# A change to a kernel

A Trainium2 kernel in Tile for eight cores. Each change is traced through the code before it is run; then its result is given, and at the end why.

## The inputs

From the reference program:

~~~python
kernel_name = 'mk_pixart_seq_d1_seqx_r4_4d4d7d'
~~~

The reference program's inputs, by name, type and shape, before any split over the cores:

~~~text
x: bfloat16 [4, 1024, 256]
cond_1024: bfloat16 [4, 256]
ctx_768: bfloat16 [4, 77, 192]
L0_xcond_ln1_w: bfloat16 [256]
L0_xcond_ln1_b: bfloat16 [256]
L0_xcond_g1_w: bfloat16 [256, 256]
L0_xcond_g1_b: bfloat16 [256]
L0_xcond_b1_w: bfloat16 [256, 256]
L0_xcond_b1_b: bfloat16 [256]
L0_xcond_ln2_w: bfloat16 [256]
L0_xcond_ln2_b: bfloat16 [256]
L0_xcond_g2_w: bfloat16 [256, 256]
L0_xcond_g2_b: bfloat16 [256]
L0_xcond_b2_w: bfloat16 [256, 256]
L0_xcond_b2_b: bfloat16 [256]
L0_xcond_sa_wq: bfloat16 [256, 1024]
L0_xcond_sa_wkv: bfloat16 [256, 2048]
L0_xcond_sa_wo: bfloat16 [1024, 256]
L0_xcond_sa_bo: bfloat16 [256]
L0_xcond_ca_lnc_w: bfloat16 [192]
L0_xcond_ca_lnc_b: bfloat16 [192]
L0_xcond_ca_wq: bfloat16 [256, 1024]
L0_xcond_ca_wkv: bfloat16 [192, 2048]
L0_xcond_ca_wo: bfloat16 [1024, 256]
L0_xcond_ca_bo: bfloat16 [256]
L0_xcond_ff_w1: bfloat16 [256, 1024]
L0_xcond_ff_b1: bfloat16 [1024]
L0_xcond_ff_w2: bfloat16 [1024, 256]
L0_xcond_ff_b2: bfloat16 [256]
~~~

## The kernel

This version passes the check below. Parts that the changes do not touch are left out, as marked.

~~~python
import contextlib
import ml_dtypes
import numpy as np
import concourse.bass as bass
import concourse.tile as tile
from concourse import mybir
from concourse.replica_groups import get_cc_xor_peer_info
F32 = mybir.dt.float32
BF = mybir.dt.bfloat16
FH = mybir.dt.float16
AF = mybir.ActivationFunctionType
ALU = mybir.AluOpType
PSUM = bass.MemoryType.PSUM
P_ = "L0_xcond_"
NT = 1024
MC = 77
GROUPS = [list(range(8))]
SHIFT = -64.0
def input_shard_spec():
    pair = ("core_a", "core_b")
    return {
        "x": (pair, None, None),
        "cond_1024": (pair, None),
        "ctx_768": (pair, None, None),
        P_ + "sa_wq": (None, "hbm"),
        P_ + "sa_wo": ("hbm", None),
    }
def _tables():
    inv = 1.0 / 10000.0 ** (np.arange(0, 64, 2, dtype=np.float64) / 64)
    ang = np.arange(NT, dtype=np.float64)[:, None] * inv[None, :]
    return np.sin(ang).T, np.cos(ang).T
def _tok_order(t):
    return np.ascontiguousarray(t.reshape(32, 2, 128, 4).transpose(0, 1, 3, 2).reshape(32, 1024))
class Step:
    def __init__(self, fn, pe, posts, deps, acc, S, group, last, late):
        self.late = late
        self.fn, self.pe, self.posts, self.deps = fn, pe, posts, deps
        self.acc, self.S, self.group, self.last = acc, S, group, last
        self.done = False
        self.pe_end = self.ready = 0.0
class Order:
    HOP = 0.12
    def __init__(self):
        self.t = 0.0
        self.free = {"D": 0.0, "A": 0.0, "G": 0.0}
        self.accs = [[0.0], [0.0]]
        self.Ss = [[0.0], [0.0], [0.0]]
        self.n_acc = 2
        self.idle = None
        self.units, self.fill = [], []
        self.log = []
    def add(self, fn, pe=0.0, posts=(), deps=(), acc=0, S=0, group=None, last=True, unit=False, late=False):
        st = Step(fn, pe, [p if isinstance(p, list) else [(p,)] for p in posts], list(deps), acc, S, group, last, late)
        (self.units if unit else self.fill).append(st)
        return st
    def start(self, st):
        t = self.t
        for d in st.deps:
            d, after_pe = d if isinstance(d, tuple) else (d, False)
            if not d.done:
                return None
            t = max(t, (d.pe_end if after_pe else d.ready) + self.HOP)
        for objs, k in ((self.accs, st.acc), (self.Ss, st.S)):
            n = self.n_acc if objs is self.accs else 3
            for o in objs[len(objs) - n:len(objs) - n + k]:
                if o[0] is None:
                    return None
                t = max(t, o[0] + 0.06)
        if st.posts and not st.S:
            t = max(t, min(self.free[alt[0][0]] for alt in st.posts[0]) - 1.2 - st.pe)
        return t
    def emit(self, st, t):
# ... lines 73 to 89 left out
        at = end + self.HOP
        for i, alts in enumerate(st.posts):
# ... lines 92 to 101 left out
            for j, (e, c) in enumerate(alt):
# ... lines 103 to 110 left out
                at += self.HOP
        st.pe_end, st.ready, st.done = end, at, True
        self.log.append((t, end, at))
        st.fn(*[p for p, a in zip(picks, st.posts) if len(a) > 1])
    def run_units(self):
        while self.units or any(st.group and not st.last for st in self.fill):
            self.step(lambda st: not st.late if self.units else bool(st.group))
    def run_rest(self):
        while self.fill:
            self.step(lambda st: True)
    def step(self, ok):
        if self.units:
            t = self.start(self.units[0])
            if t is not None and t <= self.t + 0.2:
                return self.emit(self.units.pop(0), t)
        best = None
        for st in self.fill:
            t = self.start(st) if ok(st) else None
            if t is None:
                continue
            if best is None or t < best[0] - 0.05:
                best = (t, st)
            if t <= self.t + 0.02:
                break
        if self.units:
            t = self.start(self.units[0])
            if t is not None and (best is None or t <= best[0]):
                return self.emit(self.units.pop(0), t)
        assert best is not None, "no step can start"
        self.fill.remove(best[1])
        self.emit(best[1], best[0])
class Chunk:
    def __init__(self, name, t0, n):
        self.name, self.t0, self.n = name, t0, n
        self.nt = n // 128
        self.per = 512 // n
def kernel(tc, ins, outs):
# ... lines 148 to 151 left out
    own0 = h * 512
    par0 = (1 - h) * 512
    sin_np, cos_np = _tables()
    tab_np = np.concatenate([np.tile(_tok_order(cos_np), (4, 1)), np.tile(_tok_order(sin_np), (4, 1))], 0)
    tab_d = nc.inline_tensor(tab_np.astype(np.float16), name="rope_tab")
    ck = np.concatenate([np.tile(cos_np[:, :MC], (4, 1)), np.tile(sin_np[:, :MC], (4, 1))], 1)
# ... lines 158 to 160 left out
    def G(n):
        return ins[P_ + n]
    with contextlib.ExitStack() as st:
        sb = st.enter_context(tc.tile_pool(name="sb", bufs=1))
        wk = st.enter_context(tc.tile_pool(name="wk", bufs=2))
        banks = contextlib.ExitStack()
        ps = banks.enter_context(tc.tile_pool(name="ps", bufs=3, space=PSUM))
        pa = banks.enter_context(tc.tile_pool(name="pa", bufs=2, space=PSUM))
        xt = sb.tile([128, 8, 256], BF, name="xt")
        x3 = ins["x"][0]
        sm = sb.tile([32, 128], BF, name="sm")
        nc.vector.memset(sm[:], 0.0)
        eps = sb.tile([128, 1], F32, name="eps")
        nc.vector.memset(eps[:], 1e-5)
        sm2 = sb.tile([32, 128], BF, name="sm2")
        nc.vector.memset(sm2[:], 0.0)
        gw = {n: sb.tile([128, 2, 256], BF, name=n) for n in ("g1_w", "b1_w", "g2_w", "b2_w")}
        def ld(eng, t, src):
            eng.dma_start(t, src.rearrange("(k p) m -> p k m", p=src.shape[0] // t.shape[1]))
        def ld_row(eng, t, r, k, src, w=128):
            eng.dma_start(t[r:r + k, 0:w], src.rearrange("(a b) -> a b", b=w))
        nc.sync.dma_start(xt[:, 0:4, :], x3[bass.ds(par0, 512), :].rearrange("(p j) d -> p j d", j=4))
        identh = sb.tile([128, 128], FH, name="identh")
        identb = sb.tile([128, 128], BF, name="identb")
# ... lines 185 to 193 left out
        nc.scalar.preload_act_table_set("natural_log_exp_and_others")
        nc.sync.dma_start(xt[:, 4:8, :], x3[bass.ds(own0, 512), :].rearrange("(p j) d -> p j d", j=4))
        wkv = sb.tile([128, 2, 2, 512], BF, name="wkv")
        nc.sync.dma_start(wkv[:, 0, :, :], G("sa_wkv")[:, bass.ds(own0, 512)].rearrange("(k p) m -> p k m", p=128))
        wq = sb.tile([128, 2, 512], BF, name="wq")
        ld(nc.sync, wq[:], G("sa_wq"))
        tab = sb.tile([128, 2, 1024], FH, name="tab", tag="tab")
        td = tab_d[:, :].rearrange("(t p) n -> p t n", p=128)
        nc.sync.dma_start(tab[:, :, 0:512], td[:, :, bass.ds(par0, 512)])
        nc.sync.dma_start(tab[:, :, 512:1024], td[:, :, bass.ds(own0, 512)])
        nc.sync.dma_start(wkv[:, 1, :, :], G("sa_wkv")[:, bass.ds(own0 + 1024, 512)].rearrange("(k p) m -> p k m", p=128))
        ctx = sb.tile([MC, 192], BF, name="ctx")
        nc.sync.dma_start(ctx[:], ins["ctx_768"][0])
        ckt = sb.tile([128, 2, MC], F32, name="ckt")
        nc.sync.dma_start(ckt[:], ck_d[:, :].rearrange("p (t n) -> p t n", t=2))
        cwkv = sb.tile([128, 4096], BF, name="cwkv", tag="cwkv")[0:96, :].rearrange("p (k m) -> p k m", k=2)
        ld(nc.sync, cwkv, G("ca_wkv"))
        wo = sb.tile([128, 4, 256], BF, name="wo")
        ld(nc.sync, wo[:], G("sa_wo"))
        ld(nc.sync, gw["g2_w"][:], G("g2_w"))
        ld(nc.sync, gw["b2_w"][:], G("b2_w"))
        cwq = sb.tile([128, 2, 1024], BF, name="cwq")
        ld(nc.sync, cwq[:], G("ca_wq"))
        cwo = sb.tile([128, 8, 256], BF, name="cwo")
        ld(nc.sync, cwo[:], G("ca_wo"))
        w1 = sb.tile([128, 2, 1024], BF, name="w1")
        ld(nc.sync, w1[:], G("ff_w1"))
        w2 = sb.tile([128, 8, 256], BF, name="w2")
# ... lines 222 to 226 left out
        bo = sb.tile([128, 3, 256], BF, name="bo")
        for i, n in enumerate(("sa_bo", "ca_bo", "ff_b2")):
            nc.sync.dma_start(bo[:, i, :], G(n).rearrange("(a b) -> a b", a=1).broadcast_to([128, 256]))
        V = sb.tile([128, 4160], BF, name="V", tag="V")[:].rearrange("p (t h d) -> p t h d", t=8, h=8)
        nc.gpsimd.memset(V[:, :, :, 64:65], 1.0)
        V2 = sb.tile([MC, 16, 65], BF, name="V2")
        nc.gpsimd.memset(V2[:, :, 64:65], 1.0)
        pools = {"acc": pa}
        def acc(name="acc"):
            return pools["acc"].tile([128, 512], F32, name=name, tag="acc")
        def acc16(dt, name="acch"):
            return pools["acc"].tile([128, 1024], dt, name=name, tag="acc")
        def wide(name="S"):
            return ps.tile([128, 2, 512], F32, name=name, tag="S")
        def adaln_params(i, smx, smT, gn, bn, wcol, bcol, gcol):
# ... lines 242 to 247 left out
            T = sb.tile([128, 4], F32, name=f"T{i}")
            A = sb.tile([128, 2], F32, name=f"A{i}")
            B = sb.tile([128, 2], F32, name=f"B{i}")
# ... lines 251 to 255 left out
        def small_T(smx, name):
            pt = acc16(BF)
            nc.tensor.transpose(pt[:, 0:32], smx[:, :], identb[0:32, 0:32])
            t = sb.tile([128, 32], F32, name=name)
            nc.vector.tensor_copy(t[:], pt[:, 0:32])
            return t, pt
        def ln_stats(stat_srcs, np_=128, defer=False):
            n = len(stat_srcs)
            stt = wk.tile([128, 4, 6], F32, name="stt")
            mv = wk.tile([128, 4, 2], F32, name="mv", bufs=4)
            rs = wk.tile([128, 4], F32, name="rs", bufs=4)
            for j, t in enumerate(stat_srcs):
                nc.vector.bn_stats(stt[:np_, j, :], t)
                nc.vector.bn_aggr(mv[:np_, j, :], stt[:np_, j, :])
            return (mv, rs) if defer else ln_rs(n, mv, rs, np_)
        def ln_rs(n, mv, rs, np_=128):
            nc.scalar.activation(rs[:np_, :n], mv[:np_, 0:n, 1], AF.Ln, bias=eps[:np_])
            nc.scalar.activation(rs[:np_, :n], rs[:np_, :n], AF.Exp, scale=-0.5)
            return mv, rs
        def ln_z(tiles, mv, rs, np_=128):
            d = tiles[0].shape[-1]
            z = wk.tile([128, 4, 256], FH, name="z")
            for j, t in enumerate(tiles):
                nc.vector.tensor_scalar(z[:np_, j, :d], t, mv[:np_, j, 0:1], rs[:np_, j:j + 1],
                                        ALU.subtract, ALU.mult)
            return z
        def ln_T(z, n, yT, AB, n0, act=(0, 1)):
            A, B = AB
            ps2 = [acc16(FH, "yTp") for _ in range(2)]
            for j in range(n):
                for m in range(2):
                    nc.tensor.transpose(ps2[m][:, j * 128:(j + 1) * 128], z[:, j, m * 128:(m + 1) * 128], identh[:])
            for m in range(2):
                o = yT[:, m, n0:n0 + n * 128]
                i_ = ps2[m][:, 0:n * 128]
                if act[m]:
                    nc.scalar.activation(o, i_, AF.Identity, scale=A[:, m:m + 1], bias=B[:, m:m + 1])
                else:
                    nc.vector.tensor_scalar(o, i_, A[:, m:m + 1], B[:, m:m + 1], ALU.mult, ALU.add)
        def mm2(dst, w, c, yt, n0, n):
            for k in range(2):
                nc.tensor.matmul(dst, w[:, k, c], yt[:, k, n0:n0 + n], start=(k == 0), stop=(k == 1))
        def rope_tiles():
            return (wk.tile([128, 2, 512], FH, name="mc"), wk.tile([128, 2, 512], FH, name="ms"))
        def rope_add(dst, mc, ms, sl, eng):
            eng[0].tensor_tensor(dst[:, 0, :], mc[:, 0, sl], ms[:, 1, sl], ALU.subtract)
            eng[1].tensor_tensor(dst[:, 1, :], ms[:, 0, sl], mc[:, 1, sl], ALU.add)
        yT = sb.tile([128, 2, 1024], FH, name="yT", tag="yT")
        KT = [sb.tile([128, 2, 1024], FH, name=f"KT{g}", tag=f"KT{g}") for g in range(2)]
        QT = {}
        VP = (nc.vector, nc.gpsimd)
        PP = (nc.gpsimd, nc.gpsimd)
        last_rope = []
        def rope_steps(w, col0, n0, n, dst, deps, fast=False):
            box = []
            deps = list(deps) + last_rope[-2:-1]
            tabs = tab[:, :, n0:n0 + n]
            def half(e):
                if e == 0:
                    box.extend(rope_tiles())
                p = acc("pE")
                mm2(p[:, :n], w, slice(col0 + e, col0 + 256, 2), yT, n0, n)
                for m_, ti in zip(box, (0, 1)):
                    nc.vector.tensor_tensor(m_[:, e, :n], p[:, :n], tabs[:, ti, :], ALU.mult)
                if e == 1:
                    rope_add(dst(), *box, slice(0, n), (nc.vector if fast else nc.gpsimd, nc.gpsimd))
            def both():
                box.extend(rope_tiles())
                p = acc("pEO")
                pv_ = p[:].rearrange("p (e n) -> p e n", e=2)
                for e in range(2):
                    mm2(pv_[:, e, :], w, slice(col0 + e, col0 + 256, 2), yT, n0, n)
                for m_, ti in zip(box, (0, 1)):
                    nc.vector.tensor_tensor(m_[:, :, :n], pv_, tabs[:, ti, :].unsqueeze(1).broadcast_to([128, 2, n]), ALU.mult)
                rope_add(dst(), *box, slice(0, n), (nc.gpsimd, nc.gpsimd))
# ... lines 331 to 337 left out
        def k_steps(g, c, deps, fast=False):
            return rope_steps(wkv[:, 0], g * 256, c * 512, 512, lambda: KT[g][:, :, c * 512:(c + 1) * 512], deps, fast)
        def q_steps(g, ck, deps):
            def dst():
                QT[g, ck.name] = sb.tile([128, 2, ck.n], FH, name=f"QT{g}{ck.name}")
                return QT[g, ck.name]
            return rope_steps(wq, g * 256, ck.t0 * 128, ck.n, dst, deps)
        def v_proj(t):
            p = acc("pV")
            for k in range(2):
                nc.tensor.matmul(p[:], yT[:, k, t * 128:(t + 1) * 128], wkv[:, 1, k, :], start=(k == 0), stop=(k == 1))
            nc.vector.tensor_copy(V[:, t, :, 0:64], p[:].rearrange("p (h d) -> p h d", d=64))
        R1 = sb.tile([128, 8, 8], F32, name="R1")
        R2 = sb.tile([128, 4, 16], F32, name="R2")
        class Unit:
            def __init__(self, ck, g, kts, Pt):
                self.ck, self.g, self.kts, self.Pt = ck, g, kts, Pt
            def __call__(self):
                n = self.ck.n
                S = [wide() for _ in range(2)]
# ... lines 358 to 364 left out
                for a in range(2):
                    pt_ = wk.tile([128, 2, 512], BF, name="P", tag=f"P{a}", bufs=PBUFS[a])
# ... lines 367 to 369 left out
        def pv_norm(p, slots_q, slots_h, Obv, rv):
            ns = slots_q * slots_h
            v = p[:, 0:ns * 65].rearrange("p (q h e) -> p q h e", q=slots_q, h=slots_h)
            nc.vector.reciprocal(rv, v[:, :, :, 64])
            nc.vector.tensor_tensor(Obv, v[:, :, :, 0:64], rv.unsqueeze(3).broadcast_to([128, slots_q, slots_h, 64]), ALU.mult)
# ... lines 375 to 389 left out
        def pv_steps(ck, g, Pt, deps):
            out_ = []
            for i0 in range(0, 4, ck.per):
                box, group, prev = [], [], []
                for sl in range(4):
                    L_ = sl == 3
                    st_ = O.add(lambda i0=i0, sl=sl, box=box: pv_atom(ck, g, Pt, i0, sl, box), .3,
                                [("D", .6)] if L_ else [], list(deps) + prev, acc=1 if sl == 0 else 0, group=group, last=L_)
                    prev = [(st_, True)]
                    out_.append(st_)
            return out_
        def copy(o, i_, act):
            if act:
                nc.scalar.copy(o, i_)
            else:
                nc.vector.tensor_copy(o, i_)
        def o_T(Ob, OT, qt, nm, act=False):
            p = acc16(BF, "OTp")
            for m in range(nm):
                nc.tensor.transpose(p[:, m * 128:(m + 1) * 128], Ob[:, qt, m * 128:(m + 1) * 128], identb[:])
            copy(OT[:, :, qt * 128:(qt + 1) * 128], p[:, 0:nm * 128].rearrange("p (m t) -> p m t", m=nm), act)
        def out_proj(OTs, nm, w, qt):
            p = acc("pW")
            for m in range(nm):
                nc.tensor.matmul(p[:, 0:256], OTs[:, m, qt * 128:(qt + 1) * 128], w[:, m, :], start=(m == 0), stop=(m == nm - 1))
            return p
        shift = SHIFT
        C0 = Chunk("p", 0, 512)
        OWN = [Chunk("a", 4, 256), Chunk("b", 6, 256)]
        OB = {c.name: sb.tile([128, c.nt, 512], BF, name=f"Ob{c.name}", tag=f"ob_{c.name}") for c in [C0] + OWN}
        OT = {c.name: sb.tile([128, 4, c.n], BF, name=f"OT{c.name}", tag=f"ot_{c.name}") for c in [C0] + OWN}
        part = sb.tile([128, 4, 256], BF, name="part")
        recv = sb.tile([128, 4, 256], BF, name="recv")
        K2 = sb.tile([128, 4, 3, MC], FH, name="K2")
        xr = sb.tile([128, 4, 256], F32, name="xr", tag="res")
        x1b = sb.tile([128, 4, 256], F32, name="x1_bias")
        cT = sb.tile([96, 2, MC], FH, name="cT")
        cst = []
        def ctx_stats():
            cst.append(ln_stats([ctx[:]], MC, defer=True))
        def ctx_rs():
            cst.append(ln_rs(1, *cst[0], MC))
        def ctx_T():
            zc = ln_z([ctx[:]], *cst[1], MC)
            pc = acc16(FH, "pc")
            for m in range(2):
                nc.tensor.transpose(pc[:96, m * 128:m * 128 + MC], zc[:MC, 0, m * 96:(m + 1) * 96], identh[:MC, :MC])
            for m in range(2):
                nc.vector.tensor_scalar(cT[:, m, :], pc[:96, m * 128:m * 128 + MC], smT2[:96, 16 + m:17 + m],
                                        smT2[:96, 18 + m:19 + m], ALU.mult, ALU.add)
        def ctx_k(g):
            p = acc("pK2")
            pv_ = p[:, 0:2 * MC].rearrange("p (e n) -> p e n", e=2)
            for e in range(2):
                mm2(pv_[:, e, :], cwkv, slice(g * 256 + e, g * 256 + 256, 2), cT, 0, MC)
            mc, ms = rope_tiles()
            for m_, ti in ((mc, 0), (ms, 1)):
                nc.vector.tensor_tensor(m_[:, :, :MC], pv_, ckt[:, ti, :].unsqueeze(1).broadcast_to([128, 2, MC]), ALU.mult)
            rope_add(K2[:, g, 0:2, :], mc, ms, slice(0, MC), (nc.gpsimd, nc.gpsimd))
            nc.gpsimd.tensor_scalar(K2[:, g, 2, :], K2[:, g, 0, :], -1.0, 0.0, ALU.mult, ALU.add)
        def ctx_v(g):
            p = acc("pV2")
            for k in range(2):
                nc.tensor.matmul(p[:MC, :], cT[:, k, :], cwkv[:, k, 1024 + g * 512:1024 + (g + 1) * 512],
                                 start=(k == 0), stop=(k == 1))
            nc.vector.tensor_copy(V2[:, g * 8:(g + 1) * 8, 0:64], p[:MC, :].rearrange("p (h d) -> p h d", d=64))
        POOL = [mybir.EngineType.Pool]
        def peer_send(cc, sem, dst, src, arm, rank_xor):
            pi = get_cc_xor_peer_info(arm.logical, rank_xor)
            cc.remote_dma(dst, src, remote_sem=sem, pid=pi.peer_pid, routing_id=pi.peer_routing_id,
                          dma_engine_mask=pi.peer_dma_mask)
        def arrivals(arm, rank_xor):
            return bin(get_cc_xor_peer_info(arm.logical ^ rank_xor, rank_xor).peer_dma_mask).count("1")
        def send_partial():
            flat = [t[:].rearrange("p a b -> p (a b)") for t in (recv, part)]
            with tc.collective(replica_groups=GROUPS, shared_outs=[flat[0]], sems=1) as cc:
                for arm in tc.SwitchCoreId(POOL, n=128):
                    peer_send(cc, cc.sems[0], *flat, arm, 1)
                    cc.wait_inc(cc.sems[0], arrivals(arm, 1), acquire=[flat[0]])
        EV = {}
        def ev_alloc(t0, tag, size):
            t = sb.tile([128, size], BF, name=f"every{t0}", tag=tag)[:, 0:4096].rearrange("p (t r f) -> p t r f", t=2, r=8)
            nc.gpsimd.memset(t[:, :, 1:8, :], 0.0)
            for i in range(2):
                EV[t0 + i] = t[:, i]
        def out_piece(cc, t):
            ev, sem = EV[t], cc.sems[t]
            for arm in tc.SwitchCoreId(POOL, n=128):
                r = arm.logical % 8
                if r:
                    peer_send(cc, sem, ev[:, r, :], ev[:, 0, :], arm, r)
                else:
                    cc.wait_entry_barrier(synchronizes=[])
                    cc.wait_inc(sem, sum(arrivals(arm, x) for x in range(1, 8)), acquire=[ev[:, 1:8, :]])
            nc.sync.dma_start(out.rearrange("b (r p j) d -> p (b r) j d", r=2, j=4)[:, :, t, :], ev)
        X1, X2, Y2, Y3, HT = {}, {}, {}, {}, {}
        class CA:
            def __init__(self, ck):
                self.ck, self.q4, self.P, self.Ob = ck, {}, {}, None
            def proj(self, g, act):
                n0 = self.ck.t0 * 128
                p = acc("pQ")
                pv = p[:].rearrange("p (e n) -> p e n", e=2)
                for e in range(2):
                    mm2(pv[:, e, :], cwq, slice(g * 256 + e, g * 256 + 256, 2), Y2[self.ck.name], 0, 256)
                q4 = wk.tile([128, 2, 2, 256], FH, name="q4", bufs=4)
                tb = tab[:, :, n0:n0 + 256].unsqueeze(2).broadcast_to([128, 2, 2, 256])
                if act:
                    qs = wk.tile([128, 2, 512], FH, name="qs2", tag="qs")[:, :, 0:256]
                    nc.scalar.copy(qs, pv)
                    nc.gpsimd.tensor_tensor(q4[:], qs.unsqueeze(1).broadcast_to([128, 2, 2, 256]), tb, ALU.mult)
                else:
                    nc.vector.tensor_tensor(q4[:], pv.unsqueeze(1).broadcast_to([128, 2, 2, 256]), tb, ALU.mult)
                self.q4[g] = q4
            def unit(self, u):
                S = [acc("S2") for _ in range(4)]
# ... lines 506 to 513 left out
                for i in range(4):
                    pt_ = wk.tile([128, 512], BF, name="PC", tag="PC", bufs=8)
                    nc.scalar.activation(pt_[:MC], S[i][:MC], AF.Exp, scale=0.125)
                    self.P[u, i] = pt_
            def pv(self, u, i):
                p = acc("pO2")
                for qt in range(2):
                    for gi in range(2):
                        sl = qt * 2 + gi
                        c0 = gi * 256 + qt * 128
                        nc.tensor.matmul(p[:, sl * 65:sl * 65 + 65], self.P[u, i][:MC, c0:c0 + 128],
                                         V2[:, 8 * u + 4 * gi + i, :], start=True, stop=True)
                t0 = self.ck.t0 - 4
                if self.Ob is None:
                    self.Ob = sb.tile([128, self.ck.nt, 1024], BF, name=f"Ob2{self.ck.name}", tag={"a": "KT0", "b": "KT1"}[self.ck.name])
                hh = slice(8 * u + i, 8 * u + i + 5, 4)
                pv_norm(p, 2, 2, self.Ob[:].rearrange("p q (h d) -> p q h d", d=64)[:, :, hh, :], R2[:, t0:t0 + 2, hh])
            def outT(self, qt, act):
                if qt == 0:
                    self.OT = sb.tile([128, 8, self.ck.n], BF, name=f"OT2{self.ck.name}")
                o_T(self.Ob, self.OT, qt, 8, act)
            def outW(self, qt):
                ck = self.ck
                if qt == 0:
                    X2[ck.name] = sb.tile([128, ck.nt, 256], BF, name=f"x2{ck.name}")
                p = out_proj(self.OT, 8, cwo, qt)
                nc.vector.tensor_tensor(X2[ck.name][:, qt, :], p[:, 0:256], x1b[:, ck.t0 - 4 + qt, :], ALU.add)
        def saT(ck, qt, act):
            o_T(OB[ck.name], OT[ck.name], qt, 4, act)
        def saW(ck, qt):
            if qt == 0:
                X1[ck.name] = sb.tile([128, ck.nt, 256], BF, name=f"x1{ck.name}")
            p = out_proj(OT[ck.name], 4, wo, qt)
            nc.vector.tensor_tensor(X1[ck.name][:, qt, :], p[:, 0:256], xr[:, ck.t0 - 4 + qt, :], ALU.add)
        def plus_bias(dst, src, i):
            nc.gpsimd.tensor_tensor(dst, src, bo[:, i, :].unsqueeze(1).broadcast_to(list(src.shape)), ALU.add)
        hT = {}
        def ffn1(ck, m0):
            if m0 == 0:
                hT[ck.name] = sb.tile([128, 8, 256], BF, name=f"hT{ck.name}", tag={"a": "ob_p", "b": "ot_p"}[ck.name])
            p = acc("pH")
            for i in range(2):
                mm2(p[:, i * 256:i * 256 + 256], w1, slice((m0 + i) * 128, (m0 + i + 1) * 128), Y3[ck.name], 0, 256)
            for i in range(2):
                m = m0 + i
                nc.scalar.activation(hT[ck.name][:, m, :], p[:, i * 256:i * 256 + 256], AF.Gelu, bias=smT2[:, 8 + m:9 + m])
        def ffn2(ck, qt):
            t = ck.t0 - 4 + qt
            p = acc("pF")
            for m in range(8):
                nc.tensor.matmul(p[:, 0:256], hT[ck.name][:, m, qt * 128:(qt + 1) * 128], w2[:, m, :], start=(m == 0), stop=(m == 7))
            nc.vector.tensor_tensor(EV[t][:, 0, :], p[:, 0:256], x2b[0][:, t, :], ALU.add)
        x2b = []
        A, B = OWN
        O = Order()
        PBUFS = (11, 14)
        def part_T(qt, act=0):
            o_T(OB["p"], OT["p"], qt, 4, act)
        def part_W(qt, act=0):
            p = out_proj(OT["p"], 4, wo, qt)
            copy(part[:, qt, :], p[:, 0:256], act)
        ALL = {mybir.EngineType.PE, mybir.EngineType.Activation, mybir.EngineType.DVE, mybir.EngineType.Pool}
        with tc.manual_schedule(engines=ALL):
            pd = wide("pd")
            def spin(n, w=256):
                for _ in range(n):
                    nc.tensor.matmul(pd[:, 0, 0:w], xt[:, 0, 0:128], xt[:, 0, 0:w], start=True, stop=True)
            def stats(t, j0, n):
                for j in range(j0, j0 + n):
                    nc.vector.bn_stats(t[0][:, j, :], xt[:, t[3] + j, :])
                    nc.vector.bn_aggr(t[1][:, j, :], t[0][:, j, :])
            def stat_tiles(c):
                return (wk.tile([128, 4, 6], F32, name="stt"), wk.tile([128, 4, 2], F32, name="mv", bufs=4),
                        wk.tile([128, 4], F32, name="rs", bufs=4), c)
# ... lines 588 to 590 left out
            condT = sb.tile([128, 2], BF, name="condT")
# ... lines 592 to 603 left out
            QT[0, "p"] = sb.tile([128, 2, 512], FH, name="QT0p")
# ... lines 605 to 612 left out
            qs = wk.tile([128, 2, 512], FH, name="qs", tag="qs")
            ks = wk.tile([128, 2, 512], FH, name="ks", tag="qs")
            for e in range(2):
                nc.scalar.copy(qs[:, e, :], pQ[e])
            def products(ms_, src, sl, n):
                for m_, ti in zip(ms_, (0, 1)):
                    nc.vector.tensor_tensor(m_[:, :, 0:n], src, tab[:, ti, sl].unsqueeze(1).broadcast_to([128, 2, n]), ALU.mult)
# ... lines 620 to 640 left out
            def norm_chain(key, srcs, n, dstf, AB, n0, deps, table=()):
                bx = {}
                def stat(j):
                    if j == 0:
                        bx["stt"] = wk.tile([128, 4, 6], F32, name="stt")
                        bx["mv"] = wk.tile([128, 4, 2], F32, name="mv", bufs=4)
                        bx["rs"] = wk.tile([128, 4], F32, name="rs", bufs=4)
                    nc.vector.bn_stats(bx["stt"][:, j, :], srcs(j))
                    nc.vector.bn_aggr(bx["mv"][:, j, :], bx["stt"][:, j, :])
                def rs():
                    ln_rs(n, bx["mv"], bx["rs"])
                def zz():
                    bx["z"] = ln_z([srcs(j) for j in range(n)], bx["mv"], bx["rs"])
                def tt(a0, a1):
                    ln_T(bx["z"], n, dstf(), AB(), n0, (a0, a1))
# ... lines 656 to 673 left out
            PT, U, PV = {}, {}, {}
# ... lines 675 to 700 left out
            FLEX_T = [[(("D", .35),), (("A", .5),)]]
            FLEX_W = [[(("D", .35),), (("A", .5),)]]
# ... lines 703 to 706 left out
            smT2 = sb.tile([128, 32], F32, name="smT2")
            AB2 = []
            def small2():
                p2 = acc16(BF)
                nc.tensor.transpose(p2[:, 0:32], sm2[:, :], identb[0:32, 0:32])
                nc.vector.tensor_copy(smT2[:], p2[:, 0:32])
            pT = [O.add(lambda a, qt=qt: part_T(qt, a), .3, FLEX_T, PV["p", 0] + PV["p", 1], acc=1) for qt in range(4)]
            pW = [O.add(lambda a, qt=qt: part_W(qt, a), .55, FLEX_W, [pT[qt]], acc=1) for qt in range(4)]
            snd = O.add(send_partial, 0, [("G", 1.0)], pW)
            got = O.add(lambda: None, 0, [("G", .01)], [snd])
            qdep[0, "b"] = [q_steps(0, B, [y1])]
            qdep[1, "b"] = [q_steps(1, B, [y1])]
# ... lines 719 to 738 left out
            def sa_out(ck):
                T = [O.add(lambda a, qt=qt: saT(ck, qt, a), .3, FLEX_T, PV[ck.name, 0] + PV[ck.name, 1], acc=1) for qt in range(2)]
                W = [O.add(lambda qt=qt: saW(ck, qt), .55, [("D", .4)], [T[qt], xrs[OWN.index(ck)]], acc=1) for qt in range(2)]
                t0 = ck.t0 - 4
                O.add(lambda: plus_bias(x1b[:, t0:t0 + 2, :], X1[ck.name][:], 1), 0, [("G", 1.2)], W)
                return W, O.fill[-1]
            def y2_of(ck, w):
                def dst():
                    Y2[ck.name] = sb.tile([128, 2, ck.n], FH, name=f"y2{ck.name}")
                    return Y2[ck.name]
                return norm_chain("y2", lambda j: X1[ck.name][:, j, :], 2, dst, lambda: AB1, 0, w)
            def ca_steps(ca_, y2, xb_, prev):
                ck = ca_.ck
                pj, un, pvl = [], [], []
                for u in range(2):
                    for g in (2 * u, 2 * u + 1):
                        dd = [y2] + ([(prev["un"][u], True)] if prev else [])
                        pj.append(O.add(lambda a, g=g: ca_.proj(g, a), .55, [[(("D", 1.2),), (("A", .5), ("G", 2.3))]], dd, acc=1))
                    dd = ck_ + pj[-2:] + ([(x, True) for x in prev["pv"][4 * u:4 * u + 4]] if prev else [])
                    un.append(O.add(lambda u=u: ca_.unit(u), 1.2, [("A", .5)] * 4, dd, acc=4, late=True))
                    for i in range(4):
                        pvl.append(O.add(lambda u=u, i=i: ca_.pv(u, i), .14, [("D", .6)],
                                         [un[u]] + cv + [(x, True) for x in allu], acc=1, late=True))
                T = [O.add(lambda a, qt=qt: ca_.outT(qt, a), .5, [[(("D", .6),), (("A", .9),)]], pvl, acc=1) for qt in range(2)]
                W = [O.add(lambda qt=qt: ca_.outW(qt), 1.1, [("D", .4)], [T[qt], xb_], acc=1) for qt in range(2)]
                return {"un": un, "pv": pvl, "W": W}
            def y3_of(ck, w, table=()):
                def dst():
                    Y3[ck.name] = sb.tile([128, 2, 256], FH, name=f"y3{ck.name}")
                    return Y3[ck.name]
                return norm_chain("y3", lambda j: X2[ck.name][:, j, :], 2, dst, lambda: AB2[0], 0, w, table)
            def table(name, deps):
                return O.add(lambda: nc.scalar.preload_act_table_set(name), 0, [("A", 1.3)], deps)
            def x2b_step(ck, w):
                t0 = ck.t0 - 4
                def f():
                    if not x2b:
                        x2b.append(sb.tile([128, 4, 256], F32, name="x2_bias", tag="res"))
                    plus_bias(x2b[0][:, t0:t0 + 2, :], X2[ck.name][:], 2)
                return O.add(f, 0, [("G", 1.2)], w + [(x, True) for x in saws])
            def ffn_steps(ck, y3, tb, xb_, more=()):
                f1 = [O.add(lambda m=m: ffn1(ck, m), .55, [("A", .62)], [y3, tb], acc=1) for m in range(0, 8, 2)]
                f2 = []
                for qt in range(2):
                    f2.append(O.add(lambda qt=qt: ffn2(ck, qt), 1.1, [("D", .4)], f1 + [xb_], acc=1))
                    O.add(lambda t=ck.t0 - 4 + qt: out_piece(cc[0], t), 0, [("G", 1.5)], [f2[-1], opened])
                return f1, f2
# ... lines 786 to 792 left out
            opened = O.add(lambda: cc.append(st.enter_context(tc.collective(
                replica_groups=GROUPS, shared_outs=[EV[t][:, 1:8, :] for t in range(4)], sems=4, stream="gather"))),
                0, [("G", .5)], [ev0, ev1])
            yB, _ = y2_of(B, wB)
            dA = ca_steps(caA, yA, xA, None)
            x2A = x2b_step(A, dA["W"])
            y3A, rsA = y3_of(A, dA["W"])
            dB = ca_steps(caB, yB, xB, dA)
            tb1 = table("gelu_and_others", [(x, True) for x in dB["un"]] + [(rsA, True)])
            fA, gA = ffn_steps(A, y3A, tb1, x2A)
            tb2 = table("natural_log_exp_and_others", [(x, True) for x in fA])
            x2B = x2b_step(B, dB["W"])
            y3B, rsB = y3_of(B, dB["W"], [tb2])
            tb3 = table("gelu_and_others", [(rsB, True)])
# ... lines 807 to 813 left out
            pools["acc"] = st.enter_context(tc.tile_pool(name="pt", bufs=7, space=PSUM, reuse_waits="tile"))
            pd2 = st.enter_context(tc.tile_pool(name="pd", bufs=1, space=PSUM, reuse_waits="tile"))
            pd = pd2.tile([128, 2, 256], F32, name="pd2")
            O.n_acc = 7
            O.accs = [[O.t + 1.0] for _ in range(7)]
            O.idle = spin
            O.run_rest()
~~~

## The check

Each version is built for the chip and then run in the instruction-level simulator with its race detector on. The run must end, and the outputs must be finite and agree with the reference within bounds. A version can fail by a data race, a semaphore race, a deadlock, NaN or inf, wrong values, a read of memory that it has not written, or a refusal by the build. The simulator fills memory that was never written with NaN and refuses most reads of bytes that still belong to an earlier tile. Tile gives a tile its slot at its first write; tiles of one tag take their slots in the order in which the code first writes them, while other ready work may be reordered; a deadlock over slots is found when the kernel is built.

## Change 1, to the kernel above

~~~diff
--- before.py
+++ after.py
@@ -16,14 +16,13 @@
 MC = 77
 GROUPS = [list(range(8))]
 SHIFT = -64.0
+R_MIN, R_MAX = 1e-37, 1e26
 def input_shard_spec():
     pair = ("core_a", "core_b")
     return {
         "x": (pair, None, None),
         "cond_1024": (pair, None),
         "ctx_768": (pair, None, None),
-        P_ + "sa_wq": (None, "hbm"),
-        P_ + "sa_wo": ("hbm", None),
     }
 def _tables():
     inv = 1.0 / 10000.0 ** (np.arange(0, 64, 2, dtype=np.float64) / 64)
@@ -34,6 +33,7 @@
 class Step:
     def __init__(self, fn, pe, posts, deps, acc, S, group, last, late):
         self.late = late
+        self.phase = 0
         self.fn, self.pe, self.posts, self.deps = fn, pe, posts, deps
         self.acc, self.S, self.group, self.last = acc, S, group, last
         self.done = False
@@ -46,11 +46,13 @@
         self.accs = [[0.0], [0.0]]
         self.Ss = [[0.0], [0.0], [0.0]]
         self.n_acc = 2
+        self.phase = 0
         self.idle = None
         self.units, self.fill = [], []
         self.log = []
     def add(self, fn, pe=0.0, posts=(), deps=(), acc=0, S=0, group=None, last=True, unit=False, late=False):
         st = Step(fn, pe, [p if isinstance(p, list) else [(p,)] for p in posts], list(deps), acc, S, group, last, late)
+        st.phase = self.phase
         (self.units if unit else self.fill).append(st)
         return st
     def start(self, st):
@@ -114,10 +116,10 @@
         st.fn(*[p for p, a in zip(picks, st.posts) if len(a) > 1])
     def run_units(self):
         while self.units or any(st.group and not st.last for st in self.fill):
-            self.step(lambda st: not st.late if self.units else bool(st.group))
-    def run_rest(self):
-        while self.fill:
-            self.step(lambda st: True)
+            self.step(lambda st: not st.late and st.phase == 0 if self.units else bool(st.group))
+    def run_rest(self, phase):
+        while any(st.phase <= phase for st in self.fill):
+            self.step(lambda st: st.phase <= phase)
     def step(self, ok):
         if self.units:
             t = self.start(self.units[0])
@@ -196,7 +198,7 @@
         wkv = sb.tile([128, 2, 2, 512], BF, name="wkv")
         nc.sync.dma_start(wkv[:, 0, :, :], G("sa_wkv")[:, bass.ds(own0, 512)].rearrange("(k p) m -> p k m", p=128))
         wq = sb.tile([128, 2, 512], BF, name="wq")
-        ld(nc.sync, wq[:], G("sa_wq"))
+        ld(nc.sync, wq[:], G("sa_wq")[:, bass.ds(own0, 512)])
         tab = sb.tile([128, 2, 1024], FH, name="tab", tag="tab")
         td = tab_d[:, :].rearrange("(t p) n -> p t n", p=128)
         nc.sync.dma_start(tab[:, :, 0:512], td[:, :, bass.ds(par0, 512)])
@@ -209,7 +211,7 @@
         cwkv = sb.tile([128, 4096], BF, name="cwkv", tag="cwkv")[0:96, :].rearrange("p (k m) -> p k m", k=2)
         ld(nc.sync, cwkv, G("ca_wkv"))
         wo = sb.tile([128, 4, 256], BF, name="wo")
-        ld(nc.sync, wo[:], G("sa_wo"))
+        ld(nc.sync, wo[:], G("sa_wo")[bass.ds(own0, 512), :])
         ld(nc.sync, gw["g2_w"][:], G("g2_w"))
         ld(nc.sync, gw["b2_w"][:], G("b2_w"))
         cwq = sb.tile([128, 2, 1024], BF, name="cwq")
@@ -418,8 +420,9 @@
         OWN = [Chunk("a", 4, 256), Chunk("b", 6, 256)]
         OB = {c.name: sb.tile([128, c.nt, 512], BF, name=f"Ob{c.name}", tag=f"ob_{c.name}") for c in [C0] + OWN}
         OT = {c.name: sb.tile([128, 4, c.n], BF, name=f"OT{c.name}", tag=f"ot_{c.name}") for c in [C0] + OWN}
-        part = sb.tile([128, 4, 256], BF, name="part")
-        recv = sb.tile([128, 4, 256], BF, name="recv")
+        part_t = sb.tile([128, 1026], BF, name="part")
+        recv_t = sb.tile([128, 1026], BF, name="recv")
+        part, recv = [t[:, 0:1024].rearrange("p (a b) -> p a b", a=4) for t in (part_t, recv_t)]
         K2 = sb.tile([128, 4, 3, MC], FH, name="K2")
         xr = sb.tile([128, 4, 256], F32, name="xr", tag="res")
         x1b = sb.tile([128, 4, 256], F32, name="x1_bias")
@@ -461,7 +464,7 @@
         def arrivals(arm, rank_xor):
             return bin(get_cc_xor_peer_info(arm.logical ^ rank_xor, rank_xor).peer_dma_mask).count("1")
         def send_partial():
-            flat = [t[:].rearrange("p a b -> p (a b)") for t in (recv, part)]
+            flat = [recv_t[:], part_t[:]]
             with tc.collective(replica_groups=GROUPS, shared_outs=[flat[0]], sems=1) as cc:
                 for arm in tc.SwitchCoreId(POOL, n=128):
                     peer_send(cc, cc.sems[0], *flat, arm, 1)
@@ -564,6 +567,133 @@
                 nc.tensor.matmul(p[:, 0:256], hT[ck.name][:, m, qt * 128:(qt + 1) * 128], w2[:, m, :], start=(m == 0), stop=(m == 7))
             nc.vector.tensor_tensor(EV[t][:, 0, :], p[:, 0:256], x2b[0][:, t, :], ALU.add)
         x2b = []
+        flags = sb.tile([128, 4], BF, name="flags")
+        ones = sb.tile([128, 1], BF, name="ones")
+        nc.gpsimd.memset(ones[:], 1.0)
+        nc.gpsimd.memset(part_t[:, 1024:1026], 0.0)
+        flag_i = sb.tile([1, 1], mybir.dt.int32, name="flag_i")
+        def out_of_range(R, dst):
+            a, b = R.shape[1], R.shape[2]
+            c = wk.tile([128, 4, 8], F32, name="chk", bufs=1)[:].rearrange("p a b -> p (a b)")[:, 0:a * b].rearrange("p (a b) -> p a b", a=a)
+            nc.vector.tensor_scalar(c, R, R_MIN, R_MAX, ALU.max, ALU.min)
+            nc.vector.tensor_tensor(c, c, R, ALU.not_equal)
+            n = wk.tile([128, 1], F32, name="chkn", bufs=1)
+            nc.vector.reduce_sum(n[:], c, axis=mybir.AxisListType.XY)
+            nc.vector.tensor_copy(dst, n[:])
+        def sum_flags():
+            p = acc("pflag")
+            nc.tensor.matmul(p[0:1, 0:4], ones[:], flags[:], start=True, stop=True)
+            n = wk.tile([1, 1], F32, name="chks", bufs=1)
+            nc.vector.reduce_sum(n[:], p[0:1, 0:4], axis=mybir.AxisListType.X)
+            nc.vector.tensor_scalar(flag_i[:], n[:], 1.0, 0.0, ALU.min, ALU.add)
+        def softmax_rows(srcs, n, P):
+            mx = wk.tile([128, 4], F32, name="mx")
+            ls = wk.tile([128, 4], F32, name="ls")
+            k = len(srcs)
+            for j, p in enumerate(srcs):
+                nc.vector.reduce_max(mx[:, j:j + 1], p, axis=mybir.AxisListType.X)
+            nc.vector.reduce_max(mx[:, 2:3], mx[:, 0:k], axis=mybir.AxisListType.X)
+            nc.vector.tensor_scalar(mx[:, 3:4], mx[:, 2:3], -0.125, 0.0, ALU.mult, ALU.add)
+            for j, p in enumerate(srcs):
+                nc.scalar.activation(P[:, j * n:(j + 1) * n], p, AF.Exp, scale=0.125, bias=mx[:, 3:4], accum_out=ls[:, j:j + 1])
+            nc.vector.reduce_sum(ls[:, 2:3], ls[:, 0:k], axis=mybir.AxisListType.X)
+            nc.vector.reciprocal(ls[:, 3:4], ls[:, 2:3])
+            return ls[:, 3:4]
+        def attend_with_max(caA, caB):
+            def big(name):
+                return wk.tile([128, 2, 512], BF, name=name, tag="P1", bufs=PBUFS[1])
+            def small(dt=BF):
+                t = wk.tile([128, 2, 512], dt, name="slow", tag="P0", bufs=PBUFS[0])
+                return t[:].rearrange("p a b -> p (a b)")
+            def bigh(name):
+                return wk.tile([128, 2, 512], FH, name=name, tag="P1", bufs=PBUFS[1])
+            def rope(dst, w, yt, n0, n, t0):
+                m = rope_tiles()
+                for e in range(2):
+                    p = acc("ps_e")
+                    mm2(p[:, :n], w, slice(e, 256, 2), yt, n0, n)
+                    for m_, ti in zip(m, (0, 1)):
+                        nc.vector.tensor_tensor(m_[:, e, :n], p[:, :n], tab[:, ti, t0:t0 + n], ALU.mult)
+                rope_add(dst, *m, slice(0, n), (nc.vector, nc.vector))
+            O4 = [big(f"sO{t}")[:].rearrange("p a b -> p (a b)") for t in range(4)]
+            wo4 = [big(f"swo{i}")[:].rearrange("p a (k m) -> p (a k) m", m=256) for i in range(2)]
+            for i in range(2):
+                ld(nc.sync, wo4[i], G("sa_wo")[i * 512:(i + 1) * 512, :])
+            KE, Qs = [bigh(f"sK{e}") for e in range(2)], bigh("sQ")
+            Vs = [big(f"sV{i}")[:].rearrange("p a (k m) -> p (a k) m", m=256) for i in range(2)]
+            ws = [big(f"sw{i}")[:, :, 0:256] for i in range(3)]
+            for g in range(4):
+                c = slice(g * 256, g * 256 + 256)
+                ld(nc.sync, ws[0], G("sa_wq")[:, c])
+                ld(nc.sync, ws[1], G("sa_wkv")[:, c])
+                ld(nc.sync, ws[2], G("sa_wkv")[:, 1024 + g * 256:1024 + g * 256 + 256])
+                rope(Qs[:], ws[0], yT, 512, 512, 512)
+                for hf in range(2):
+                    rope(KE[hf][:], ws[1], yT, hf * 512, 512, hf * 512)
+                for kt in range(8):
+                    p = acc("sV")
+                    for k in range(2):
+                        nc.tensor.matmul(p[:, 0:256], yT[:, k, kt * 128:(kt + 1) * 128], ws[2][:, k, :], start=(k == 0), stop=(k == 1))
+                    nc.vector.tensor_copy(Vs[kt // 4][:, kt % 4, :], p[:, 0:256])
+                for t in range(4):
+                    for i in range(4):
+                        r = slice(32 * i, 32 * i + 32)
+                        S = [acc("sS") for _ in range(2)]
+                        for hf in range(2):
+                            for e in range(2):
+                                nc.tensor.matmul(S[hf][:], Qs[r, e, t * 128:(t + 1) * 128], KE[hf][r, e, :],
+                                                 start=(e == 0), stop=(e == 1))
+                        P = small()
+                        rcp = softmax_rows([x[:] for x in S], 512, P)
+                        pt = acc16(BF)
+                        for kt in range(8):
+                            nc.tensor.transpose(pt[:, kt * 128:(kt + 1) * 128], P[:, kt * 128:(kt + 1) * 128], identb[:])
+                        PTs = small()
+                        nc.vector.tensor_copy(PTs, pt[:])
+                        p = acc("sO")
+                        for kt in range(8):
+                            nc.tensor.matmul(p[:, 0:64], PTs[:, kt * 128:(kt + 1) * 128], Vs[kt // 4][:, kt % 4, i * 64:i * 64 + 64],
+                                             start=(kt == 0), stop=(kt == 7))
+                        hh = 4 * g + i
+                        nc.vector.tensor_scalar(O4[t][:, hh * 64:hh * 64 + 64], p[:, 0:64], rcp, 0.0, ALU.mult, ALU.add)
+            for t in range(4):
+                pt = acc16(BF)
+                for m in range(8):
+                    nc.tensor.transpose(pt[:, m * 128:(m + 1) * 128], O4[t][:, m * 128:(m + 1) * 128], identb[:])
+                OTs = small()
+                nc.vector.tensor_copy(OTs, pt[:])
+                p = acc("sW")
+                for m in range(8):
+                    nc.tensor.matmul(p[:, 0:256], OTs[:, m * 128:(m + 1) * 128], wo4[m // 4][:, m % 4, :], start=(m == 0), stop=(m == 7))
+                ck = OWN[t // 2]
+                nc.gpsimd.tensor_tensor(x1b[:, t, :], xt[:, 4 + t, :], bo[:, 0, :], ALU.add)
+                nc.vector.tensor_tensor(X1[ck.name][:, t % 2, :], p[:, 0:256], x1b[:, t, :], ALU.add)
+                nc.gpsimd.tensor_tensor(x1b[:, t, :], X1[ck.name][:, t % 2, :], bo[:, 1, :], ALU.add)
+            for ca_ in (caA, caB):
+                ck = ca_.ck
+                tiles = [X1[ck.name][:, j, :] for j in range(2)]
+                z = ln_z(tiles, *ln_stats(tiles))
+                ln_T(z, 2, Y2[ck.name], AB1, 0, (0, 0))
+                n0 = ck.t0 * 128
+                for g in range(4):
+                    q = small(FH)[:, 0:512].rearrange("p (e n) -> p e n", e=2)
+                    rope(q, cwq[:, :, g * 256:g * 256 + 256], Y2[ck.name], 0, 256, n0)
+                    for qt in range(2):
+                        for i in range(4):
+                            r = slice(32 * i, 32 * i + 32)
+                            S = acc("sS")
+                            for e in range(2):
+                                nc.tensor.matmul(S[:, 0:MC], q[r, e, qt * 128:(qt + 1) * 128], K2[r, g, e, :], start=(e == 0), stop=(e == 1))
+                            P = small()
+                            rcp = softmax_rows([S[:, 0:MC]], MC, P)
+                            pt = acc16(BF)
+                            nc.tensor.transpose(pt[:MC, 0:128], P[:, 0:MC], identb[:])
+                            PTs = small()
+                            nc.vector.tensor_copy(PTs[:MC, 0:128], pt[:MC, 0:128])
+                            p = acc("sO")
+                            hh = 4 * g + i
+                            nc.tensor.matmul(p[:, 0:64], PTs[:MC, 0:128], V2[:, hh, 0:64], start=True, stop=True)
+                            nc.vector.tensor_scalar(ca_.Ob[:, qt, hh * 64:hh * 64 + 64], p[:, 0:64], rcp, 0.0, ALU.mult, ALU.add)
         A, B = OWN
         O = Order()
         PBUFS = (11, 14)
@@ -712,7 +842,8 @@
                 nc.vector.tensor_copy(smT2[:], p2[:, 0:32])
             pT = [O.add(lambda a, qt=qt: part_T(qt, a), .3, FLEX_T, PV["p", 0] + PV["p", 1], acc=1) for qt in range(4)]
             pW = [O.add(lambda a, qt=qt: part_W(qt, a), .55, FLEX_W, [pT[qt]], acc=1) for qt in range(4)]
-            snd = O.add(send_partial, 0, [("G", 1.0)], pW)
+            fp = O.add(lambda: out_of_range(R1[:, 0:4, :], part_t[:, 1024:1025]), 0, [("D", .7)], PV["p", 0] + PV["p", 1])
+            snd = O.add(send_partial, 0, [("G", 1.0)], pW + [fp])
             got = O.add(lambda: None, 0, [("G", .01)], [snd])
             qdep[0, "b"] = [q_steps(0, B, [y1])]
             qdep[1, "b"] = [q_steps(1, B, [y1])]
@@ -759,9 +890,10 @@
                     for i in range(4):
                         pvl.append(O.add(lambda u=u, i=i: ca_.pv(u, i), .14, [("D", .6)],
                                          [un[u]] + cv + [(x, True) for x in allu], acc=1, late=True))
-                T = [O.add(lambda a, qt=qt: ca_.outT(qt, a), .5, [[(("D", .6),), (("A", .9),)]], pvl, acc=1) for qt in range(2)]
-                W = [O.add(lambda qt=qt: ca_.outW(qt), 1.1, [("D", .4)], [T[qt], xb_], acc=1) for qt in range(2)]
-                return {"un": un, "pv": pvl, "W": W}
+                return {"un": un, "pv": pvl}
+            def out_steps(ca_, xb_, d):
+                T = [O.add(lambda a, qt=qt: ca_.outT(qt, a), .5, [[(("D", .6),), (("A", .9),)]], d["pv"], acc=1) for qt in range(2)]
+                return [O.add(lambda qt=qt: ca_.outW(qt), 1.1, [("D", .4)], [T[qt], xb_], acc=1) for qt in range(2)]
             def y3_of(ck, w, table=()):
                 def dst():
                     Y3[ck.name] = sb.tile([128, 2, 256], FH, name=f"y3{ck.name}")
@@ -795,9 +927,17 @@
                 0, [("G", .5)], [ev0, ev1])
             yB, _ = y2_of(B, wB)
             dA = ca_steps(caA, yA, xA, None)
+            dA["W"] = out_steps(caA, xA, dA)
             x2A = x2b_step(A, dA["W"])
+            dB = ca_steps(caB, yB, xB, dA)
+            chk = [O.add(lambda: nc.vector.tensor_copy(flags[:, 0:1], recv_t[:, 1024:1025]), 0, [("D", .1)], [got])]
+            for k_, (R, pv_) in enumerate(((R1[:, 4:8, :], PV["a", 0] + PV["a", 1] + PV["b", 0] + PV["b", 1]),
+                                           (R2[:, 0:2, :], dA["pv"]), (R2[:, 2:4, :], dB["pv"]))):
+                chk.append(O.add(lambda R=R, k_=k_: out_of_range(R, flags[:, k_ + 1:k_ + 2]), 0, [("D", .7)], pv_))
+            O.add(sum_flags, .1, [("D", .3)], chk, acc=1)
+            O.phase = 1
+            dB["W"] = out_steps(caB, xB, dB)
             y3A, rsA = y3_of(A, dA["W"])
-            dB = ca_steps(caB, yB, xB, dA)
             tb1 = table("gelu_and_others", [(x, True) for x in dB["un"]] + [(rsA, True)])
             fA, gA = ffn_steps(A, y3A, tb1, x2A)
             tb2 = table("natural_log_exp_and_others", [(x, True) for x in fA])
@@ -817,4 +957,13 @@
             O.n_acc = 7
             O.accs = [[O.t + 1.0] for _ in range(7)]
             O.idle = spin
-            O.run_rest()
+            O.run_rest(0)
+            bad = nc.values_load(flag_i[0:1, 0:1], min_val=0, max_val=1,
+                                 skip_runtime_bounds_check_because="the loaded value is a count clamped to at most 1")
+            with tc.If(bad > 0):
+                attend_with_max(caA, caB)
+                for qt in range(2):
+                    caA.outT(qt, 0)
+                    caA.outW(qt)
+                plus_bias(x2b[0][:, 0:2, :], X2["a"][:], 2)
+            O.run_rest(1)
~~~

### Trace

1. Hunks in order:
 - `input_shard_spec` drops sa_wq and sa_wo; the loads slice them by `own0`.
 - `Step` and `Order` gain `phase`, and `run_rest` takes a phase.
 - `part` and `recv` become views of [128,1026] tiles, which are sent whole.
 - New tiles `flags`, `ones`, `flag_i`; new functions `out_of_range`, `sum_flags`, `softmax_rows`, `attend_with_max` (whose tags include P0, P1, mc, ms, acc).
 - `fp` joins the deps of `snd`; `out_steps` is split from `ca_steps`.
 - Four checks and one sum; then a register load, `tc.If`, and phase 1.

2. Are the weight slices right? `wq` is [128,2,512], and a 512-column cut of a 256-row matrix gives k=2, m=512. `wo` is [128,4,256], from 512 rows. The K and V loads already use `own0`, so the Q heads, K heads and wo rows name the same half. That agrees.

3. The message. `part_t[:, 1024:1026]` is zeroed on Pool, then `out_of_range(R1[:, 0:4, :], part_t[:, 1024:1025])` writes column 1024. `pW` fills 0:1024. `snd` depends on `pW + [fp]`, so every sent byte has a writer, and Tile sees the accesses. On arrival `acquire=[flat[0]]` covers all 1026 columns, and the flag copy depends on `got`. The received column 1025 is never read.

4. The checks. R1 slices are [128,4,8] and R2 slices [128,2,16]: 32 elements each, and the `chk` tile holds 4*8=32. A partition's count is at most 32, exact in bf16. The columns of `flags` are 0 from recv and 1, 2, 3 from the loop: all four have a writer before `sum_flags`, whose deps are `chk`. The matmul has lhsT [128,1] and rhs [128,4], so its output is [1,4] in one acc bank. Its reduction lands in fp32 and is clamped to 1 in int32 `flag_i`. With SHIFT=-64 and scores near zero, the sum is about 1024*1.6e-28=1.6e-25, so R is about 6e24, below 1e26. Ordinary inputs should therefore leave the flag at 0, and the branch is not taken.

5. Phases. `run_units` admits late-free phase-0 steps; grouped PV steps were added with phase 0. `run_rest(0)` needs all phase-0 deps in phase 0: `dA["W"]`, `x2A`, `dB` and `chk` are added before `O.phase = 1`. `dB["W"]`, y3A, both Gelu tables, the FFN and the out pieces are phase 1. No phase-0 step visibly waits on a phase-1 one. The table inside the branch is still the exp and ln set, since `tb1` comes later.

6. Slots of tag P1, 14 in all: O4 takes 4, wo4 2, KE 2, Qs 1, Vs 2, ws 3. The total is 14, so no fifteenth is asked for. P0 has 11; each head takes P and PTs and drops them. Cross-attention holds q plus a pair. PSUM acc has 7: two S, pt and p make 4. No slot cycle appears.

7. Operands in the branch. The matmuls with `r = 32*i` start at 0, 32, 64, 96 for both operands; each head's S is its own acc tile, so two row tiles do not share a live bank. On this the Trainium skill (PSUM) warns of different row tiles writing one bank; separate tiles close it. GpSimd reads only SBUF: xt, bo, X1, X2. The bf16 transposes write [128,1024] bf16 tiles at unit step. Each DVE op takes at most one PSUM input. `K2[r, g, e, :]` for e=0,1 holds the rotated halves, and `hh = 4*g+i` matches `8*u + 4*gi + i` with g=2u+gi.

8. Which tiles does the branch bind anew? In `attend_with_max`, X1, Y2, `ca_.Ob` and x1b are written through existing tiles, so when the branch is skipped their old contents remain under the same tile. After it the branch calls `caA.outT(qt, 0)` and `caA.outW(qt)` for qt 0, 1. In `outT`, `if qt == 0: self.OT = sb.tile(...)` makes a second OT2a tile, written and read only inside the branch. That one does no harm.

9. In `outW`, `if qt == 0: X2[ck.name] = sb.tile([128, ck.nt, 256], BF, name=f"x2{ck.name}")` runs again for A. Python executes this while tracing, whatever the flag holds. So `X2["a"]` now names a second tile of the same name, in a pool with bufs=1. Phase 0 wrote the first x2a in `dA["W"]`, and `x2A` read it. The second takes the slot at its first write, the `tensor_tensor` of `outW(0)`, which stands inside `tc.If(bad > 0)`.

10. Who reads the second tile later? `y3_of(A, ...)` is phase 1 and passes `lambda j: X2[ck.name][:, j, :]`; the lookup happens when the step is emitted in `run_rest(1)`, after the rebinding. The visible `stat` issues `bn_stats(bx["stt"][:, j, :], srcs(j))`, and `zz` reads it too. So for j=0 and j=1 the reads name the second x2a.

11. With flag 0, at run time: the first x2a was written, the `If` body is skipped, and the two writes to the second x2a never execute. `bn_stats` then reads bytes last written as the first x2a. Does a line outside the branch write the second tile? `outW` for A is called only in phase 0 (first tile) and inside the branch; `caB` uses "x2b". None does. Could the identical address save it? The values would be right, but the bytes still belong to the earlier tile, and the check refuses such a read.

12. Remaining places. `x2b[0]` is reused without rebinding, so its skipped update is safe. `hT` takes ob_p in phase 1 only. `yT` and `tab` must still be live in the branch; the visible users of the reused tags are V, cwkv, KT0/1, ob_p, ot_p and res, though the tag lines of `ev0` and `ev1` are left out. `emit` and part of `norm_chain` are left out; the visible part of `norm_chain` suffices.

13. Weighing: the arithmetic, slots and sends hold. The one fault found is the rebinding of `X2["a"]` inside a branch that ordinary data skip, followed by unconditional reads in phase 1. It is met on every schedule, before any output. What remains uncertain is whether ownership follows the executed write or the allocation at build time. The forecast is a refused read of another tile's bytes.

Verdict before the run: it reads memory that it has not written, or goes out of bounds (chance of passing: 35 in 100).

### Result

The version read memory that it had not written, or went out of bounds.

~~~text
concourse.bass_interp.WorkerFailure: Worker process crashed during simulation: 1 (exit code 1), 2 (exit code 1), 3 (exit code 1), 4 (exit code 1), 5 (exit code 1), 6 (exit code 1), 7 (exit code 1), 8 (exit code 1)
Worker 1 raised RuntimeError: Attempt to read data for sbuf tensor x2a_6875 (id: 812) accessed memory that's potentially conflicting with
- x2a_2539 (line 541, id: 218)
~~~

## Trying a fix

Steps 9 to 11 found this fault. All eight workers crash; worker 1's message names x2a_6875 (id 812), the tile that `outW(0)` binds inside `tc.If(bad > 0)`, as read while the bytes still belong to x2a_2539 (id 218), the phase-0 tile. The repair has to keep one tile for A.

~~~diff
--- before.py
+++ after.py
@@ -538,5 +538,5 @@
             def outW(self, qt):
                 ck = self.ck
-                if qt == 0:
+                if ck.name not in X2:
                     X2[ck.name] = sb.tile([128, ck.nt, 256], BF, name=f"x2{ck.name}")
                 p = out_proj(self.OT, 8, cwo, qt)
~~~

The branch now overwrites the tile that phase 0 filled, so `bn_stats` in phase 1 has a writer on both paths. No tile or byte of space is added. The other results of the branch, X1, Y2, `Ob`, x1b and `x2b[0]`, already go through existing tiles, and the second OT2a is read only inside it. The remaining risk is a fault hidden behind the first one in phase 1 or in left-out lines; it weighs little. Chance of passing: 80 in 100.

The patched version passed the check.

The pass confirms that one x2a tile for both calls removes the refused read, and it shows no further fault on the paths that ran; the patched version was not run on a chip. The patch only quiets the check: by the code, a skipped branch leaves the same values in the same slot with or without it. It gives up no part of the change. `outT` still holds `if qt == 0:` before its own allocation; nothing after the branch reads the second OT2a, so mending it is optional.

## Why change 1 failed

The rule comes from the message and the stated check: bytes belong to the tile last actually written there, and tracing a call inside a runtime `If` binds names without running its writes. Before the change `outW(0)` was called once per chunk, so `if qt == 0:` allocated once.

On a chip (not run) both tiles share the one slot of tag x2a, `bufs=1`, so a skipped branch leaves the right values there. By the code only the checker objects.

The trace in hindsight. Steps 9 to 11 decided it: the second binding, the late lookup and the skipped writes. Recounted: the P1 tiles, 4+2+2+1+2+3, give 14, equal to `PBUFS[1]`; 1024 times 1.6e-28 gives 1.6e-25, whose reciprocal of about 6e24 lies under `R_MAX`; the acc tiles that one self-attention head allocates come to 4, with 7 slots.

The doubt left in step 13 is settled: ownership follows the executed write, since the read was refused although step 11 expected right values. The refusal also implies that worker 1 skipped the branch, for a taken one would have written both halves of the second tile first. Step 12 rested partly on left-out lines, those of `ev0`, `ev1` and part of `norm_chain`; the printed `stat` sufficed. The patched version still has the conditional body, and no run here shows that its taken path is right.

To carry over. When a helper that allocates a tile and stores it in a Python dictionary is called again inside a runtime `If`, check which tile later unconditional code looks up, and whether that tile is written when the branch is skipped.
